# A change to a kernel

A Trainium2 kernel in raw Bass. Each change is traced through the code before it is run; then its result is given, and at the end why.

## The inputs

From the reference program:

~~~python
kernel_name = 'mk_flamingo_gated_d4_seqx_r8_63cf46'
~~~

The reference program's inputs, by name, type and shape:

~~~text
x: float32 [4, 256, 128]
ctx_1024: float32 [4, 1601, 128]
ctxb_2048x8: float32 [4, 1601, 8]
mask_1x1xSxS2_bk1: bool [1, 1, 256, 1601]
g_xattn: float32 [4]
g_ffn: float32 [4]
L0_xattn_Wq: float32 [128, 128]
L0_xattn_bq: float32 [128]
L0_xattn_Wk: float32 [128, 128]
L0_xattn_bk: float32 [128]
L0_xattn_Wv: float32 [128, 128]
L0_xattn_bv: float32 [128]
L0_xattn_Wo: float32 [128, 128]
L0_xattn_bo: float32 [128]
L0_ffn_W_fc: float32 [512, 128]
L0_ffn_ln_w: float32 [512]
L0_ffn_ln_b: float32 [512]
L0_ffn_W_proj: float32 [128, 512]
L1_xattn_q_w: float32 [128, 128]
L1_xattn_q_b: float32 [128]
L1_xattn_k_w: float32 [128, 128]
L1_xattn_k_b: float32 [128]
L1_xattn_v_w: float32 [128, 128]
L1_xattn_v_b: float32 [128]
L1_xattn_kg_w: float32 [128, 128]
L1_xattn_kg_b: float32 [128]
L1_xattn_vg_w: float32 [128, 128]
L1_xattn_vg_b: float32 [128]
L1_xattn_out_w: float32 [128, 128]
L1_xattn_out_b: float32 [128]
L1_xattn_gate: float32 []
L1_ffn_Wr: float32 [128, 8]
L1_ffn_W1: float32 [8, 128, 512]
L1_ffn_b1: float32 [8, 512]
L1_ffn_W2: float32 [8, 512, 128]
L1_ffn_b2: float32 [8, 128]
L2_xattn_wq: float32 [128, 128]
L2_xattn_wk: float32 [128, 128]
L2_xattn_wv: float32 [128, 128]
L2_xattn_wo: float32 [128, 128]
L2_ffn_w_freq_real: float32 [128, 128]
L2_ffn_w_freq_imag: float32 [128, 128]
L2_ffn_bias: float32 [128]
L3_xattn_Wq: float32 [128, 128]
L3_xattn_Wk: float32 [128, 128]
L3_xattn_Wv: float32 [128, 128]
L3_xattn_Wo: float32 [128, 128]
L3_ffn_gate_w: float32 [128, 8]
L3_ffn_gate_b: float32 [8]
L3_ffn_w1: float32 [8, 128, 256]
L3_ffn_b1: float32 [8, 256]
L3_ffn_w2: float32 [8, 256, 128]
L3_ffn_b2: float32 [8, 128]
~~~

## The kernel

This version passes the check below. Parts that the changes do not touch are left out, as marked.

~~~python
from contextlib import ExitStack
import concourse.bass as bass
from concourse import mybir
F32 = mybir.dt.float32
F16 = mybir.dt.float16
U8 = mybir.dt.uint8
ALU = mybir.AluOpType
ACT = mybir.ActivationFunctionType
AX = mybir.AxisListType
P = 128
B, S, D = 4, 256, 128
H, DH = 16, 8
S2 = 1601
TOK = B * S
LAYERS = 4
NT = TOK // P
QT = S // P
HG = 4
UNITS = B * H // HG
PAUSE = 2
PAIRS = HG // 2
R = 32
KQ = 3 * DH
# ... lines 24 to 30 left out
WSCALE = 256.0
FULL = S2 // P
TAIL = S2 - FULL * P
KT = FULL + 1
LKT = S // P
VW = D
E1, HID0, HID1, HID3 = 8, 512, 512, 256
# ... lines 38 to 43 left out
    banks = [f % size for f in range(n)]
# ... lines 45 to 47 left out
class Run:
    def __init__(self, index, layer, nk, mask, before):
        self.index, self.layer, self.nk, self.mask = index, layer, nk, mask
        self.ctx = {0: 0, 2: 1, 3: 2, 4: 3}.get(index)
        self.local = nk == S
        self.turn, self.ahead = (0, 5) if self.local else (3, 7)
# ... lines 54 to 61 left out
        self.banks = ring(2 * self.fills, 3)
# ... lines 63 to 66 left out
        self.fill0 = before.fill0 + UNITS * before.fills if before else 0
        self.step0 = before.step0 + UNITS * before.kt if before else 0
# ... lines 69 to 75 left out
    def rows(self, h):
        return slice(0, P) if self.local else slice(2 * R * h, 2 * R * h + 2 * R)
# ... lines 78 to 88 left out
    def use(self, n, k, first=False):
        return self.use0 + (k - (k > self.turn) if first else n * self.uses - 1 + k)
    def slot(self, par, k, first=False):
        return (k - (k > self.turn) if first else par + 1 + k) % 2
    def pieces(self, first=False):
        return [(k, None if k == self.turn else k - (k > self.turn)) for k in range(self.uses) if not (first and k == self.turn)]
def runs():
    out = []
    for layer, nk, mask in ((0, S2, False), (1, S, False), (1, S2, False), (2, S2, False), (3, S2, True)):
        out.append(Run(len(out), layer, nk, mask, out[-1] if out else None))
# ... lines 99 to 104 stand in the diff
FREE_UP, FREE_HID, FREE_ACC, FREE_W = 4, 3, 8, 4
ROUTE_V = [(3, 12, 0), (15, 24, 12)]
# ... lines 107 to 111 left out
SQ = {n: i for i, (n, _) in enumerate(SQUARE)}
# ... lines 113 to 120 left out
ZCOL = _at
# ... lines 122 to 127 left out
NROW = _at
WQ = ["L0_xattn_Wq", "L1_xattn_q_w", "L2_xattn_wq", "L3_xattn_Wq"]
WO = ["L0_xattn_Wo", "L1_xattn_out_w", "L2_xattn_wo", "L3_xattn_Wo"]
WK = ["L0_xattn_Wk", "L1_xattn_k_w", "L1_xattn_kg_w", "L2_xattn_wk", "L3_xattn_Wk"]
WV = ["L0_xattn_Wv", "L1_xattn_v_w", "L1_xattn_vg_w", "L2_xattn_wv", "L3_xattn_Wv"]
BQ = ["L0_xattn_bq", "L1_xattn_q_b", None, None]
BK = ["L0_xattn_bk", "L1_xattn_k_b", "L1_xattn_kg_b", None, None]
BV = ["L0_xattn_bv", "L1_xattn_v_b", "L1_xattn_vg_b", None, None]
BO = ["L0_xattn_bo", "L1_xattn_out_b", None, None]
def flamingo(nc, a, out):
    ctx = ExitStack()
    with ctx:
        def sb(name, shape, dt=F32):
            return ctx.enter_context(nc.sbuf_tensor(name, shape, dt))
        def sem(name):
            return ctx.enter_context(nc.semaphore(name))
# ... lines 144 to 153 left out
        rows = sb("rows", [1, NROW])
# ... lines 155 to 157 left out
        ctxT = sb("ctxT", [P, 2, S2])
        k1c = sb("k1c", [P, 2, S2 + 1], F16)
        k2c = sb("k2c", [P, 2, S2 + 1], F16)
        v_all = sb("v_all", [P, B, KT, VW])
# ... lines 162 to 166 left out
        q2c = sb("q2c", [P, TOK], F16)
        kp1 = [sb(f"kp1_{i}", [P, S2 + 1], F16) for i in range(2)]
        kp2 = [sb(f"kp2_{i}", [P, KT * P], F16) for i in range(2)]
        qp1 = [sb(f"qp1_{i}", [P, HG, S], F16) for i in range(2)]
        qp2 = [sb(f"qp2_{i}", [P, HG, S], F16) for i in range(2)]
        vg = [sb(f"vg_{i}", [P, KT, HG, R]) for i in range(2)]
        early_mem = [sb(f"early_{i}", [P, 2, HG, S]) for i in range(2)]
# ... lines 174 to 182 left out
        on_loc = sb("on_loc", [P, NT, D])
# ... lines 184 to 191 left out
        lgate = sb("lgate", [P, 3])
# ... lines 193 to 198 left out
        a12 = sb("a12", [P, 2, D])
# ... lines 200 to 227 left out
        maskX = wsq[:, 0:SQ["L3_xattn_Wq"], :].rearrange("p k d -> p (k d)").bitcast(F16)[:, 0:KT * S].rearrange(
            "p (k q) -> p k q", q=S)
        masked = [m.bitcast(F16)[:, 0:2 * (S2 // 4 + 1)].rearrange("p (z n) -> p z n", z=2)
                  for m in (wfcT[:, :], wprT[:, :, :].rearrange("p c d -> p (c d)"))]
# ... lines 232 to 245 stand in the diff
               for part in range(2)] for i in range(2)]
        ws = [[[free16[:, (16 + 4 * i + 2 * k + part) * 512:(17 + 4 * i + 2 * k + part) * 512] for part in range(2)]
# ... lines 248 to 253 stand in the diff
        pa = [ctx.enter_context(nc.psum_tensor(f"score_ring_{i}", [P, 2, 512], F32)) for i in range(2)]
        pe_ = [ctx.enter_context(nc.psum_tensor(f"exp_ring_{i}", [P, 512], F32)) for i in range(3)]
        po = ctx.enter_context(nc.psum_tensor("pv_bank", [P, 512], F32))
        PB = [pa[0][:, 0, :], pa[0][:, 1, :], pa[1][:, 0, :], pa[1][:, 1, :],
              pe_[0][:, :], pe_[1][:, :], pe_[2][:, :], po[:, :]]
        ctxT_d = dram("ctxT_d", [B, P, S2], F32)
        k_d = [dram(f"k_d{r.index}", [UNITS, P, r.nk], F16) for r in RUNS]
# ... lines 261 to 263 left out
        q_units = q_d.rearrange("(u i) n -> u (i n)", i=HG)[:, 0:P * HG * S].rearrange("u (p i q) -> u p i q", p=P, i=HG)
# ... lines 265 to 267 left out
        dconst = sem("dconst")
        padded0, padded, q_zero = sem("padded0"), sem("padded"), sem("q_zero")
        w_turned, w_kept = sem("w_turned"), sem("w_kept")
        prep_v = sem("prep_v")
        prep_a = sem("prep_a")
        prep_p = sem("prep_p")
        ctx_t, ctx_e = sem("ctx_t"), sem("ctx_e")
        prep_w, prep_p0, f_ve, f_rs, r_acc = [sem(n) for n in ("prep_w", "prep_p0", "f_ve", "f_rs", "r_acc")]
        ctx_in, ctx_out, c_ld, k_out, in1, in1x, in2, m_in, e_w = [
# ... lines 277 to 284 stand in the diff
        mask_t, mask_e, prep_m, mask_x = [sem(n) for n in ("mask_t", "mask_e", "prep_m", "mask_x")]
        fill, exped = sem("fill"), sem("exped")
        pv, o_ok, vg_ok = sem("pv"), sem("o_ok"), sem("vg_ok")
        o_t, o_rec, o_inv, o_n, o_add, on_t, on_e, y_ps, y_t, x_ok = [
            sem(n) for n in ("o_t", "o_rec", "o_inv", "o_n", "o_add", "on_t", "on_e", "y_ps", "y_t", "x_ok")]
        f_up, f_act, f_st0, f_st, f_n, f_t, f_ht, f_dn, f_x = [
            sem(n) for n in ("f_up", "f_act", "f_st0", "f_st", "f_n", "f_t", "f_ht", "f_dn", "f_x")]
        r_ps, r_v, r_a, r_ct, r_cc, r_b = [sem(n) for n in ("r_ps", "r_v", "r_a", "r_ct", "r_cc", "r_b")]
        e_up, e_act, e_dn, e_acc, e_b = [sem(n) for n in ("e_up", "e_act", "e_dn", "e_acc", "e_b")]
# ... lines 294 to 297 left out
        sq = lambda name: wsq[:, SQ[name], :]
        col = lambda name, k=0: cols[:, (COL[name] if name else ZCOL) + k:(COL[name] if name else ZCOL) + k + 1]
        row = lambda name, n: spread[:, ROW[name or "zero"]:ROW[name or "zero"] + n]
        def ln_at(layer, ffn):
            return 2 * layer + ffn
        def query_rows(b, part):
            heads = q_d[HG * 4 * b:HG * 4 * b + HG * 4, 0:R * HG * S].rearrange("u (r c) -> u r c", r=R)
            return heads[:, DH * part:DH * part + DH, 0:S]
        @block.sync
        def _(sp):
            sp.dma_start(x[:, :, :], a["x"].rearrange("b (t p) d -> p (b t) d", p=P)).then_inc(ld_x, 16)
            def ctx_load(b):
                if b >= 2:
                    sp.wait_ge(ctx_t, 4 * (b - 1))
                sp.dma_start(ctx_raw[:, b % 2, 0:FULL, :],
                             a["ctx_1024"][b, 0:FULL * P, :].rearrange("(t p) d -> p t d", p=P)
                             ).then_inc(ctx_in[b % 2], 16)
                sp.dma_start(ctx_raw[0:TAIL, b % 2, FULL, :], a["ctx_1024"][b, FULL * P:S2, :]
                             ).then_inc(ctx_in[b % 2], 16)
# ... lines 317 to 344 left out
            def split_rows(dst, b, part):
                v = dst[4 * b:4 * b + 4].rearrange("g (i r) n -> (g i) r n", r=R)
                return v[:, DH * part:DH * part + DH, :]
            def constant_rows(r):
                for b in range(B):
                    sp.dma_start(k_d[r.index][4 * b:4 * b + 4].rearrange("g (i r) n -> (g i) r n", r=R)[:, KQ:R, :],
# ... lines 351 to 399 stand in the diff
                sp.wait_ge(k_1, 4 * (n + 1))
                for part in (0, 2):
# ... lines 402 to 421 stand in the diff
            def loads_start(r):
                pass1(r, 0, 0)
# ... lines 424 to 429 stand in the diff
                    sp.sem_inc(passed_sp, 1)
                    sp.wait_ge(in2[par], IN_DMAS * (r.u0 + n - par + 2))
                    sp.sem_inc(passed_sp, 1)
                    if r.local:
                        sp.dma_start(qp2[par][KQ:KQ + 1, :, :], ms[par][:, :]).then_inc(m_in[par], 16)
                        return
                    for h in range(PAIRS):
                        lo = 2 * R * h + KQ
# ... lines 438 to 458 left out
            def experts(l, which, w_up_d, w_dn_d, hid):
                cc = hid // P
                with sp.Fori(0, E1 // 2) as t:
                    for k in range(2):
                        sp.wait_ge(e_w2, FREE_W - 2 + 2 * (E1 * which + 2 * t + k))
                        sp.dma_start(w_up[k][:, 0:hid], w_up_d[2 * t + k]).then_inc(e_w[k], 16)
# ... lines 465 to 481 stand in the diff
                    experts(l, 1, a["L3_ffn_w1"], a["L3_ffn_w2"], HID3)
            sp.wait_ge(x_ok, 2 * NT * LAYERS)
# ... lines 484 to 486 left out
        def _(pool):
# ... lines 488 to 520 left out
            def expert_bias(which, hid, bcol):
                cc = hid // P
                biases = cols[:, COL[bcol]:COL[bcol] + E1 * cc].rearrange("p (e c) -> p e c", c=cc)
                with pool.Fori(0, E1 // 2) as t:
                    for k in range(2):
# ... lines 526 to 528 left out
                        pool.sem_inc(passed_p, 1)
                        pool.tensor_scalar(wus[k][0][:, 0:hid], w_up[k][:, 0:hid], WSCALE, None, ALU.mult
# ... lines 531 to 536 stand in the diff
                    pool.wait_ge(lv_ok, NT)
                else:
                    pool.wait_ge(v_ok, 4 * B * (r.ctx + 1))
                def copy(b, g, par):
                    src = v[:, b, :, R * g:R * g + R].rearrange("p k (j d) -> p k j d", d=DH)
                    if r.layer == 0:
                        pool.tensor_tensor(vg[par][:, :, :, 0:DH], src,
                                           gate[:, b, :].unsqueeze(2).unsqueeze(3).broadcast_to([P, KT, HG, DH]),
                                           ALU.mult).then_inc(vg_ok, 1)
# ... lines 546 to 551 left out
                for g in range(2, 4):
                    pool.wait_ge(pv, FREE_PT + r.step0 + (g - 1) * r.kt)
                    copy(0, g, g % 2)
                with pool.Fori(1, B) as b:
                    for g in range(4):
                        pool.wait_ge(pv, FREE_PT + r.step0 + (4 * b + g - 1) * r.kt)
                        copy(b, g, g % 2)
# ... lines 559 to 571 stand in the diff
                    for r in RUNS[1:3]:
                        for b in range(B):
                            pool.dma_start(
                                k_d[r.index][4 * b:4 * b + 4].rearrange("g (i r) n -> (g i) r n", r=R)[:, KQ:R, :],
                                one16[:, 0:r.nk]).then_inc(padded, 16)
                    pool.wait_ge(prep_v, 3)
                for r in RUNS:
# ... lines 579 to 587 stand in the diff
                    for m in range(2):
                        half = slice(4 * m, 4 * m + 4)
                        pool.wait_ge(f_st, 4 * (m + 1))
                        pool.tensor_scalar(var_eps[:, half], mv[:, half, 1], LN_EPS, None, ALU.add
# ... lines 592 to 596 left out
        def _(act):
# ... lines 598 to 641 left out
            def ctx_turned(b):
                if b >= 2:
                    act.wait_ge(ctx_out[b % 2], 16 * (b // 2))
                for m in range(4):
                    k = min(4 * P, S2 - m * 4 * P)
                    act.wait_ge(ctx_t, 4 * b + m + 1)
                    act.activation(ctxT[:, b % 2, m * 4 * P:m * 4 * P + k], PB[4 + m][:, 0:k], ACT.Copy
                                   ).then_inc(ctx_e, 1)
            def normT(s):
# ... lines 651 to 656 stand in the diff
                for b in range(B):
                    n = B * g + b
                    if r.layer == 0:
                        if b == 2:
                            weights()
                        if b:
                            ctx_turned(b)
                    if n >= 2:
                        act.wait_ge(k_out[b % 2], 48 * (n // 2))
                    for c in range(4):
                        lo = c * w + min(c, 1)
                        act.wait_ge(k_ps, 4 * n + c + 1)
                        act.activation(k1c[:, b % 2, lo:lo + w + (c == 0)], PB[c][:, 0:w + (c == 0)], ACT.Identity,
                                       bias=col(BK[r.index])).then_inc(k_1, 1)
                    for c in range(0 if BV[r.index] else 4):
                        k = 4 if c < 3 else 1
                        pr = P if c < 3 else TAIL
                        act.wait_ge(v_ps, 4 * n + c + 1)
                        act.activation(v_all[0:pr, b, 4 * c:4 * c + k, :],
                                       PB[4 + c][0:pr, 0:k * VW].rearrange("p (k d) -> p k d", k=k), ACT.Copy
                                       ).then_inc(v_ok, 1)
            def q_split(l):
# ... lines 679 to 685 stand in the diff
                for m in range(2):
                    act.wait_ge(lk_ps, m + 1)
                    act.activation(lk1[:, m * 512:m * 512 + 512], PB[2 + m], ACT.Identity,
                                   bias=col(BK[LOCAL])).then_inc(lk_1, 1)
            def attention(r):
                def evac(n):
                    act.wait_ge(pv, FREE_PT + r.step0 + (n + 1) * r.kt)
                    act.activation(o_all[:, n, :], po[:, 0:S], ACT.Copy).then_inc(o_ok, 1)
# ... lines 694 to 710 left out
                unit(UNITS - 1, 1)
                evac(UNITS - 1)
            def post(l):
                for m in range(2):
# ... lines 715 to 720 stand in the diff
                for m in range(2):
                    for c in range(4):
                        act.wait_ge(f_t, 4 * m + c + 1)
                        act.activation(hT[m][:, c, :], PB[c], ACT.Identity, scale=col("L0_ffn_ln_w", c),
                                       bias=col("L0_ffn_ln_b", c)).then_inc(f_ht, 1)
            def route(which):
                for m in range(2):
# ... lines 728 to 733 stand in the diff
                    act.wait_ge(r_ct, 2 * which + m + 1)
                    act.activation(combT[:, m * 512:m * 512 + 512], PB[2 + m][0:E1, :], ACT.Copy).then_inc(r_cc, 1)
# ... lines 736 to 741 stand in the diff
                        for hf in range(2):
                            act.wait_ge(e_dn, FREE_HID + 2 * E1 * which + 2 * (2 * t + k) + hf - 1)
                            for c in range(cc):
                                act.wait_ge(e_up, up0 + (2 * t + k) * 2 * cc + hf * cc + c + 1)
                                act.activation(hT[hf][:, c, :], PB[(hf * cc + c) % 4], func,
                                               bias=b1_now[k][:, c:c + 1], scale=1.0 / WSCALE)
                                act.activation(hs[hf][0][:, c, :], PB[(hf * cc + c) % 4], func,
                                               bias=b1_now[k][:, c:c + 1], scale=1.0 / WSCALE).then_inc(e_act, 1)
            ctx_turned(0)
            spread_vectors()
            for l in range(LAYERS):
                normT(ln_at(l, 0))
# ... lines 754 to 769 stand in the diff
                if l == 3:
# ... lines 771 to 773 left out
        def _(dve):
            dve.memset(qp2[1][:, :, :], 0.0).then_inc(dconst, 1)
            dve.memset(cols_raw[:, :], 0.0).then_inc(dconst, 1)
            dve.memset(rows[0:1, :], 0.0).then_inc(dconst, 1)
# ... lines 778 to 838 left out
            def k_split(r):
                g = r.ctx
                w = S2 // 4
                for b in range(B):
                    n = B * g + b
                    if r.layer == 0 and b == 2:
                        weights()
                    if n >= 2:
                        dve.wait_ge(k_out[b % 2], 48 * (n // 2))
                    for c in range(4):
                        lo = c * w + min(c, 1)
                        hi = lo + w + (c == 0)
                        dve.wait_ge(k_1, 4 * n + c + 1)
                        dve.scalar_tensor_tensor(out=k2c[:, b % 2, lo:hi], in0=PB[c][:, 0:hi - lo],
                                                 scalar=col(BK[r.index]), in1=k1c[:, b % 2, lo:hi],
                                                 op0=ALU.add, op1=ALU.subtract).then_inc(k_2, 1)
                    for c in range(4 if BV[r.index] else 0):
                        k = 4 if c < 3 else 1
                        pr = P if c < 3 else TAIL
                        dve.wait_ge(v_ps, 4 * n + c + 1)
                        dve.tensor_tensor(v_all[0:pr, b, 4 * c:4 * c + k, :],
                                          PB[4 + c][0:pr, 0:k * VW].rearrange("p (k d) -> p k d", k=k),
                                          row(BV[r.index], D)[0:pr].unsqueeze(1).broadcast_to([pr, k, D]),
                                          ALU.add).then_inc(v_ok, 1)
# ... lines 863 to 888 left out
                def piece(n, par, k, j, first):
                    qt, ((i, c), _) = r.step(j)
                    w = r.chunks[c][1]
                    src = pa[r.slot(par, k, first)][:, :, 0:w]
                    dve.wait_ge(score, r.use(n, k, first) + 1)
                    if r.mask:
                        dve.wait_ge(score_free, r.use(n, k, first) + (k != r.turn + 1))
                        dve.sem_inc(passed, 1)
                        dve.tensor_tensor_reduce(
                            out=masked[j % 2][:, :, 0:w], in0=src,
                            in1=mask_add[:, qt, c:c + 2, 0:w],
                            scale=1.0, scalar=-3.0e38, op0=ALU.add, op1=ALU.max,
                            accum_out=mx[par][:, qt * HG + i, c // 2:c // 2 + 1]).then_inc(score_free, 1)
                    else:
                        dst = mx[par][:, qt * HG:qt * HG + HG, c].rearrange("p (z m) -> p z m", z=2)[:, :, i]
                        dve.tensor_reduce(dst, src, AX.X, ALU.max).then_inc(score_free, 1)
# ... lines 905 to 1078 left out
            def experts_out(which, s, gate_col, then):
                dve.wait_ge(e_acc, 8 + 4 * 2 * E1 * (which + 1))
                for m in range(2):
                    dve.scalar_tensor_tensor(out=x[:, 4 * m:4 * m + 4, :], in0=acc[:, 4 * m:4 * m + 4, :],
                                             scalar=tg[:, gate_col:gate_col + 1], in1=x[:, 4 * m:4 * m + 4, :],
                                             op0=ALU.mult, op1=ALU.add).then_inc(x_ok, 4)
# ... lines 1085 to 1089 left out
            for l in range(LAYERS):
                norm(ln_at(l, 0))
# ... lines 1092 to 1100 stand in the diff
                        heads_out(r)
                residual(n_res, 6, BO[l], l, y_ps, 2 * l, ln_at(l, 1))
                n_res += 1
                after = ln_at(l + 1, 0) if l + 1 < LAYERS else None
# ... lines 1105 to 1117 left out
        def _(pe):
# ... lines 1119 to 1187 left out
            def kv(r):
# ... lines 1189 to 1191 left out
                for b in range(B):
# ... lines 1193 to 1201 left out
                    for c in range(4):
# ... lines 1203 to 1205 left out
                        pe.matmul(PB[c][:, 0:w + (c == 0)], sq(WK[r.index]), ctxT[:, b % 2, lo:lo + w + (c == 0)],
                                  start=True, stop=True).then_inc(k_ps, 1)
                    for c in range(4):
                        if b:
                            pe.wait_ge(v_ok, 4 * (n - 1) + c + 1)
                        for k in range(4 * c, min(4 * c + 4, KT)):
                            pr = P if k < FULL else TAIL
                            ins = pe.matmul(PB[4 + c][0:pr, (k % 4) * VW:(k % 4) * VW + VW],
                                            ctxT[:, b % 2, k * P:k * P + pr], sq(WV[r.index]), start=True, stop=True)
# ... lines 1215 to 1220 stand in the diff
                    pe.matmul(PB[2 + m], sq(WQ[l]), xnT[:, m * 512:m * 512 + 512], start=True, stop=True
                              ).then_inc(q_ps, 1)
            def local_kv():
                pe.wait_ge(q_f, 4)
# ... lines 1225 to 1234 left out
            def attention(r):
# ... lines 1236 to 1241 left out
                def piece(n, par, k, first=False, half=0):
                    use, slot = r.use(n, k, first), r.slot(par, k, first)
                    if k == r.turn:
                        pe.wait_ge(m_ok, r.u0 + n)
                        turn(1 - par, slot, use)
                        return
                    j = k - (k > r.turn)
                    pe.wait_ge(score_free, use + FREE_SCORE - 1)
                    if j == 0:
                        pe.wait_ge(in1[par], IN_DMAS * (r.u0 + n - par + 2))
                        if r.mask:
                            pe.wait_ge(in1x[par], 2 * IN_DMAS * (n - par + 2))
                    qt, banks = r.step(j)
                    w = r.chunks[banks[0][1]][1]
                    if r.mask:
                        pe.sem_inc(passed_pe, 1)
                    for z in (half, 1 - half):
                        i, c = banks[z]
                        at, rows_ = r.chunks[c][0], r.rows(i // 2)
                        q_now, k_now = qp1[par], kp1[par]
                        if r.mask and z:
                            rows_, q_now, k_now = r.rows(1 - i // 2), qpx[par], kpx[par]
                        for t in range(2 if r.mask else 1):
                            q = slice(2 * R * t, 2 * R * t + 2 * R) if r.mask else slice(0, P)
                            ins = pe.matmul(pa[slot][q, z, 0:w],
                                            q_now[rows_, i, qt * P + q.start:qt * P + q.stop],
                                            k_now[rows_, at:at + w], start=True, stop=True)
                    ins.then_inc(score, 1)
# ... lines 1270 to 1309 left out
                def unit(n, par, prev=True, ahead="unit"):
# ... lines 1311 to 1318 left out
                    for s in range(r.kt):
# ... lines 1320 to 1336 left out
                        elif prev:
                            product(n - 1, 1 - par, r.kt + s - r.lag)
                        if ahead is None and s == r.kt // 2:
# ... lines 1340 to 1349 stand in the diff
                    unit(2 * t + 2, 0)
                unit(UNITS - 3, 1)
                unit(UNITS - 2, 0, ahead="rest")
                unit(UNITS - 1, 1, ahead=None)
# ... lines 1354 to 1406 left out
            def ffn2():
                for T in range(NT):
# ... lines 1409 to 1412 left out
                    if T % 4 == 3:
                        ins.then_inc(f_dn, 1)
            def route(which, l):
                for T in range(NT):
                    if T % 4 == 0:
                        pe.wait_ge(ln_xt, 2 * ln_at(l, 1) + T // 4 + 1)
# ... lines 1419 to 1424 stand in the diff
                    if T % 4 == 3:
# ... lines 1426 to 1432 left out
                        ins.then_inc(r_b, 1)
            def experts(which, hid):
# ... lines 1435 to 1440 stand in the diff
                    for c in range(cc):
                        pe.wait_ge(e_act, FREE_UP + act0 + e * 2 * cc + hf * cc + c - 3)
                        for i, (wp, xp) in enumerate(PRODUCTS):
# ... lines 1444 to 1471 left out
            for l in range(LAYERS):
                normT(ln_at(l, 0))
# ... lines 1474 to 1493 stand in the diff
_OUT = (B, S, D)
_NAMES = (["x", "ctx_1024", "ctxb_2048x8", "mask_1x1xSxS2_bk1"] + [n for n, _ in SQUARE] + [n for n, _ in COLS]
          + [n for n, _ in ROWS if n != "zero"]
# ... lines 1497 to 1516 left out
~~~

## The check

Each version is built for the chip and then run in the instruction-level simulator with its race detector on. The run must end, and the outputs must be finite and agree with the reference within bounds. A version can fail by a data race, a semaphore race, a deadlock, NaN or inf, wrong values, a read of memory that it has not written, or a refusal by the build. The simulator fills memory that was never written with NaN and refuses most reads of bytes that still belong to an earlier tile.

## Change 1, to the kernel above

~~~diff
--- before.py
+++ after.py
@@ -99,6 +99,20 @@
     return out
 RUNS = runs()
 LOCAL = 1
+LONG = [r for r in RUNS if not r.local]
+def kv_jobs():
+    keys = [("k", b, c) for b in range(B) for c in range(4)]
+    return keys, [("v", b, c) for b in (2, 3, 0, 1) for c in range(4)]
+KEY_JOBS, VALUE_JOBS = kv_jobs()
+AFTER_PROJECT, AFTER_FFN, AFTER_QUERIES = KEY_JOBS[0:4], KEY_JOBS[4:8], KEY_JOBS[8:16]
+VALUES_FIRST, VALUES_NEXT = 8, 2
+SCRATCH = 8
+def nth_v(g, b, c):
+    return 4 * B * g + (VALUE_JOBS.index(("v", b, c)) if g else 4 * b + c)
+def key_cols(c):
+    w = S2 // 4
+    lo = c * w + min(c, 1)
+    return lo, lo + w + (c == 0)
 IN_DMAS = 16 * 2 // 2
 DIAG = R * HG * S + S
 FREE_SCORE, FREE_EXP, FREE_PT, FREE_PV = 2, 5, 4, 1
@@ -232,14 +246,16 @@
         kpx = [m.bitcast(F16)[:, 0:S2] for m in (v_loc[:, :, :, :].rearrange("p b k d -> p (b k d)"),
                                                  on_loc[:, :, :].rearrange("p t d -> p (t d)"))]
         qpx = [m[:, :].bitcast(F16).rearrange("p (i q) -> p i q", q=S) for m in w_up]
+        scratch = [m[:, i, :, :].rearrange("p b q -> p (b q)")[:, 512 * h:512 * h + S2 // 4 + 1]
+                   for m in early_mem for i in range(2) for h in range(2)]
         ctx_raw = o_all[:, :, :].rearrange("p u q -> p (u q)")[:, 0:2 * KT * D].rearrange(
             "p (b k d) -> p b k d", b=2, d=D)
         mask8 = kp1[1][:, 0:S2].bitcast(U8).rearrange("p (t n) -> p t n", t=QT)
         wfc_raw = kp1[0][:, 0:2 * HID0].bitcast(F32).rearrange("p (c d) -> p c d", d=D)
         wpr_raw = kp2[0][:, 0:2 * HID0].bitcast(F32)
         gate_in = kp2[1][:, 0:2 * B * KT * 8].bitcast(F32).rearrange("p (b k c) -> p b k c", b=B, k=KT)
-        above, tied = [k2c[:, i, 0:2 * NT * E1 * E1].bitcast(F32).rearrange("p (t e j) -> p t e j", t=NT, e=E1)
-                       for i in range(2)]
+        above, tied = [m[:, 0:2 * NT * E1 * E1].bitcast(F32).rearrange("p (t e j) -> p t e j", t=NT, e=E1)
+                       for m in kp2]
         lk1, lk2 = [xn[:, 4 * i:4 * i + 4, :].rearrange("p t d -> p (t d)").bitcast(F16) for i in range(2)]
         free16 = v_all[:, :, :, :].rearrange("p b k d -> p (b k d)").bitcast(F16)
         hs = [[free16[:, (2 * i + part) * 4 * 512:(2 * i + part + 1) * 4 * 512].rearrange("p (c n) -> p c n", c=4)
@@ -248,6 +264,7 @@
                for k in range(2)] for i in range(2)]
         wus, wds = ws
         xs = [q1c, q2c]
+        vb_now = a12[:, 0, :]
         onT = qf
         acc = on
         ytmp = on_loc
@@ -277,8 +294,10 @@
             [sem(f"{n}_{i}") for i in range(2)] for n in ("ctx_in", "ctx_out", "c_ld", "k_out", "in1", "in1x", "in2", "m_in", "e_w")]
         ln_st, ln_mv, ln_ve, ln_rs, ln_xn, ln_t, ln_xt = [
             sem(n) for n in ("ln_st", "ln_mv", "ln_ve", "ln_rs", "ln_xn", "ln_t", "ln_xt")]
-        q_ps, q_f, q_1, q_2, q_out, q_out2 = [sem(n) for n in ("q_ps", "q_f", "q_1", "q_2", "q_out", "q_out2")]
-        k_ps, v_ps, k_1, k_2, v_ok = [sem(n) for n in ("k_ps", "v_ps", "k_1", "k_2", "v_ok")]
+        q_ps, q_f, q_1, q_2, q_b0, q_b0p, q_out, q_out2 = [
+            sem(n) for n in ("q_ps", "q_f", "q_1", "q_2", "q_b0", "q_b0p", "q_out", "q_out2")]
+        k_ps, v_ps, k_1, k_f, k_2, v_ok, vb_row, vb_add = [
+            sem(n) for n in ("k_ps", "v_ps", "k_1", "k_f", "k_2", "v_ok", "vb_row", "vb_add")]
         lk_ps, lk_1, lk_2, lk_out, lv_ok = [sem(n) for n in ("lk_ps", "lk_1", "lk_2", "lk_out", "lv_ok")]
         score, score_free = sem("score"), sem("score_free")
         mx_done, m_ok = sem("mx_done"), sem("m_ok")
@@ -351,49 +370,54 @@
                                  one16[:, 0:r.nk]).then_inc(padded0, 16)
             def k_prep(r):
                 g = r.ctx
-                if r.layer == 0:
-                    sp.wait_ge(dconst, 5)
-                    constant_rows(r)
-                    ctx_load(2)
-                else:
+                sp.wait_ge(dconst, 5)
+                constant_rows(r)
+                ctx_load(2)
+                q_store(0)
+                for b in range(B):
+                    sp.wait_ge(ctx_e, 4 * b + 4)
+                    sp.dma_start(ctxT_d[b], ctxT[:, b % 2, :]).then_inc(ctx_out[b % 2], 16)
+                    if b == 0:
+                        ctx_load(3)
+                    k_store(r, g, b)
+                    if b == 1:
+                        sp.wait_ge(q_out, 16 * 12)
+                        sp.wait_ge(padded0, 16 * B)
+                        sp.wait_ge(dconst, 9)
+                        sp.wait_ge(prep_w, 10)
+                        sp.wait_ge(prep_v, 10)
+                        sp.wait_ge(prep_m, QT)
+                        sp.wait_ge(k_out[0], 48 * (B // 2 * g + 1))
+                        loads_start(r)
+            def keys_early(r):
+                g = r.ctx
+                if g == 1:
                     for i in range(2):
                         sp.wait_ge(ctx_out[i], 16 * B // 2)
-                    c_load(r, g, 0)
-                    c_load(r, g, 1)
-                q_store(r.layer)
+                for b in range(2):
+                    sp.wait_ge(k_ps, 4 * B * g)
+                    sp.wait_ge(v_ps, 4 * B * g)
+                    c_load(b)
+                for b in range(2):
+                    sp.wait_ge(k_ps, 4 * (B * g + b + 1))
+                    c_load(b + 2)
+                    k_store(r, g, b)
+            def keys_late(r):
+                g = r.ctx
+                for b in range(2):
+                    sp.wait_ge(k_ps, 4 * (B * g + b + 3))
+                    sp.wait_ge(v_ps, nth_v(g, b + 2, 3) + 1)
+                    c_load(b)
+            def queries_out(r):
+                q_store(r.layer, (0,), q_b0)
                 if r.mask:
                     for i in range(2):
                         sp.dma_start(maskX[2 * R * i:2 * R * i + 2 * R, :, :],
                                      maskT[2 * R * (1 - i):2 * R * (1 - i) + 2 * R, :, :]).then_inc(mask_x, 16)
-                for b in range(B):
-                    if r.layer == 0:
-                        sp.wait_ge(ctx_e, 4 * b + 4)
-                        sp.dma_start(ctxT_d[b], ctxT[:, b % 2, :]).then_inc(ctx_out[b % 2], 16)
-                        if b == 0:
-                            ctx_load(3)
-                    elif b + 2 < B:
-                        c_load(r, g, b + 2)
-                    k_store(r, g, b)
-                    if b == 1:
-                        sp.wait_ge(q_out, 16 * (12 + 8 * r.layer))
-                        if r.layer:
-                            sp.wait_ge(q_out2, 16 * 4 * r.layer)
-                        if r.layer == 0:
-                            sp.wait_ge(padded0, 16 * B)
-                            sp.wait_ge(dconst, 9)
-                            sp.wait_ge(prep_w, 10)
-                            sp.wait_ge(prep_v, 10)
-                            sp.wait_ge(prep_m, QT)
-                        if r.layer == 1:
-                            sp.wait_ge(padded, 16 * B * 2)
-                            sp.wait_ge(lk_out, 16 * 12)
-                        else:
-                            sp.wait_ge(k_out[0], 48 * (B // 2 * g + 1))
-                        loads_start(RUNS[LOCAL] if r.layer == 1 else r)
-            def c_load(r, g, b):
-                n = B * g + b
-                sp.wait_ge(k_ps, 4 * (n - 1))
-                sp.wait_ge(v_ps, 4 * (n - 1))
+            def all_queries(l):
+                sp.wait_ge(q_out, 16 * (12 + 6 * l))
+                sp.wait_ge(q_out2, 16 * 3 * l)
+            def c_load(b):
                 sp.dma_start(ctxT[:, b % 2, :], ctxT_d[b]).then_inc(c_ld[b % 2], 16)
             def k_store(r, g, b):
                 n = B * g + b
@@ -402,20 +426,26 @@
                     sp.dma_start(split_rows(k_d[r.index], b, part), k1c[:, b % 2, 0:S2]).then_inc(k_out[b % 2], 16)
                 sp.wait_ge(k_2, 4 * (n + 1))
                 sp.dma_start(split_rows(k_d[r.index], b, 1), k2c[:, b % 2, 0:S2]).then_inc(k_out[b % 2], 16)
-            def q_store(l):
+            def q_store(l, batches=range(B), out_sem=q_out):
                 sp.wait_ge(q_2, 2 * (l + 1))
                 if l == 0:
                     sp.wait_ge(q_zero, 16)
-                for b in range(B):
+                for b in batches:
                     for part, src in ((0, q1c), (1, q1c), (2, q2c))[:2 if l else 3]:
-                        sp.dma_start(query_rows(b, part), src[:, b * S:b * S + S]).then_inc(q_out, 16)
-            def pass1(r, n, par):
-                sp.dma_start(kp1[par][:, 0:r.nk], k_d[r.index][n]).then_inc(in1[par], 16)
-                sp.dma_start(qp1[par][:, :, :], q_units[n]).then_inc(in1[par], 16)
-                if r.mask:
-                    for h in range(PAIRS):
-                        sp.dma_start(kpx[par][r.rows(1 - h), :], k_d[r.index][n, r.rows(h), :]).then_inc(in1x[par], 16)
-                        sp.dma_start(qpx[par][r.rows(1 - h), :, :], q_units[n, r.rows(h)]).then_inc(in1x[par], 16)
+                        sp.dma_start(query_rows(b, part), src[:, b * S:b * S + S]).then_inc(out_sem, 16)
+            def pass1(r, n, par, keys=True, queries=True):
+                if keys:
+                    sp.dma_start(kp1[par][:, 0:r.nk], k_d[r.index][n]).then_inc(in1[par], 16)
+                    if r.mask:
+                        for h in range(PAIRS):
+                            sp.dma_start(kpx[par][r.rows(1 - h), :], k_d[r.index][n, r.rows(h), :]
+                                         ).then_inc(in1x[par], 16)
+                if queries:
+                    sp.dma_start(qp1[par][:, :, :], q_units[n]).then_inc(in1[par], 16)
+                    if r.mask:
+                        for h in range(PAIRS):
+                            sp.dma_start(qpx[par][r.rows(1 - h), :, :], q_units[n, r.rows(h)]
+                                         ).then_inc(in1x[par], 16)
             def pass2(r, n, par):
                 sp.dma_start(kp2[par][:, 0:r.nk], k_d[r.index][n]).then_inc(in2[par], 16)
                 sp.dma_start(qp2[par][:, :, :], q_units[n]).then_inc(in2[par], 16)
@@ -424,6 +454,15 @@
                 pass1(r, 1, 1)
                 if r.u0:
                     sp.wait_ge(fill, r.fill0)
+                pass2(r, 0, 0)
+            def loads_after_queries(r):
+                sp.wait_ge(k_out[0], 48 * (B // 2 * r.ctx + 1))
+                pass1(r, 0, 0, queries=False)
+                sp.wait_ge(q_b0, 32 * r.layer)
+                sp.wait_ge(q_b0p, 16 * r.layer)
+                pass1(r, 0, 0, keys=False)
+                pass1(r, 1, 1)
+                sp.wait_ge(fill, r.fill0)
                 pass2(r, 0, 0)
             def loads(r):
                 def maxima(n, par):
@@ -465,17 +504,34 @@
                         sp.dma_start(w_dn[k][:, 0:cc, :],
                                      w_dn_d[2 * t + k].rearrange("(c p) d -> p c d", p=P)).then_inc(e_w[k], 16)
             for l in range(LAYERS):
-                for r in RUNS:
-                    if r.layer == l and not r.local:
-                        k_prep(r)
-                for r in RUNS:
-                    if r.layer == l:
-                        if not r.local:
-                            for i in range(2):
-                                sp.wait_ge(k_out[i], 48 * (B // 2) * (r.ctx + 1))
-                            if r.layer == 1:
-                                loads_start(r)
-                        loads(r)
+                r = LONG[l]
+                if l == 0:
+                    k_prep(r)
+                else:
+                    queries_out(r)
+                    if l > 1:
+                        loads_after_queries(r)
+                    q_store(l, range(1, B))
+                    for b in range(2, B):
+                        k_store(r, r.ctx, b)
+                    if l == 1:
+                        sp.wait_ge(q_b0, 32)
+                        sp.wait_ge(q_b0p, 16)
+                        all_queries(l)
+                        sp.wait_ge(padded, 16 * B * 2)
+                        sp.wait_ge(lk_out, 16 * 12)
+                        loads_start(RUNS[LOCAL])
+                        loads(RUNS[LOCAL])
+                for i in range(2):
+                    sp.wait_ge(k_out[i], 48 * (B // 2) * (r.ctx + 1))
+                if l == 1:
+                    loads_start(r)
+                if l:
+                    keys_late(r)
+                    all_queries(l)
+                loads(r)
+                if l + 1 < LAYERS:
+                    keys_early(LONG[l + 1])
                 if l == 1:
                     experts(l, 0, a["L1_ffn_W1"], a["L1_ffn_W2"], HID1)
                 if l == 3:
@@ -531,6 +587,17 @@
                                            ).then_inc(e_w1, 1)
                         pool.tensor_scalar(wds[k][0][:, 0:hid], w_dn[k][:, 0:cc, :].rearrange("p c d -> p (c d)"),
                                            WSCALE, None, ALU.mult).then_inc(e_w1, 1)
+            def key_seconds(r, jobs):
+                g = r.ctx
+                for job in jobs:
+                    _, b, c = job
+                    n, m, (lo, hi) = B * g + b, KEY_JOBS.index(job), key_cols(c)
+                    if c == 0:
+                        pool.wait_ge(k_out[b % 2], 48 * (n // 2))
+                    pool.wait_ge(k_1, 4 * n + c + 1)
+                    pool.wait_ge(k_f, len(KEY_JOBS) * (g - 1) + m + 1)
+                    pool.tensor_tensor(k2c[:, b % 2, lo:hi], scratch[m % SCRATCH][:, 0:hi - lo], k1c[:, b % 2, lo:hi],
+                                       ALU.subtract).then_inc(k_2, 1)
             def unit_v(r):
                 v = v_loc if r.local else v_all
                 if r.local:
@@ -559,13 +626,16 @@
             for l in range(LAYERS):
                 norm(ln_at(l, 0))
                 if l:
+                    key_seconds(LONG[l], AFTER_FFN if l != 2 else [])
                     pool.wait_ge(q_2, 2 * (l + 1))
                     for b in range(B):
                         pool.dma_start(
                             query_rows(b, 2),
-                            q2c[:, b * S:b * S + S]).then_inc(q_out2, 16)
+                            q2c[:, b * S:b * S + S]).then_inc(q_out2 if b else q_b0p, 16)
                 if l == 1:
                     local_store()
+                if l:
+                    key_seconds(LONG[l], AFTER_QUERIES)
                 if l == 0:
                     weights([w for w in enumerate(SQUARE) if w[1][1]])
                     pool.wait_ge(dconst, 5)
@@ -579,9 +649,17 @@
                     if r.layer == l:
                         unit_v(r)
                 if l == 1:
+                    pool.wait_ge(o_n, NT * 2)
+                    pool.tensor_scalar(vb_now, row(BV[2], D), lgate[:, 2:3], None, ALU.mult).then_inc(vb_row, 1)
+                    pool.wait_ge(vb_row, 1)
+                    pool.tensor_tensor(on_loc[:, :, :], on_loc[:, :, :], vb_now.unsqueeze(1).broadcast_to([P, NT, D]),
+                                       ALU.add).then_inc(vb_add, 1)
+                    pool.wait_ge(vb_add, 1)
                     pool.wait_ge(o_n, NT * 3)
                     pool.tensor_tensor(on[:, :, :], on[:, :, :], on_loc[:, :, :], ALU.add).then_inc(o_add, 1)
                 norm(ln_at(l, 1))
+                if l + 1 < LAYERS:
+                    key_seconds(LONG[l + 1], AFTER_PROJECT + (AFTER_FFN if l == 1 else []))
                 if l in (1, 3):
                     expert_bias(l // 2, HID1 if l == 1 else HID3, "L1_ffn_b1" if l == 1 else "L3_ffn_b1")
                 if l == 0:
@@ -651,6 +729,29 @@
                 for m in range(2):
                     act.wait_ge(ln_t, 2 * s + m + 1)
                     act.activation(xnT[:, m * 512:m * 512 + 512], PB[m], ACT.Copy).then_inc(ln_xt, 1)
+            def key_firsts(r, jobs, banks):
+                g = r.ctx
+                for at, job in enumerate(jobs):
+                    _, b, c = job
+                    n, m, (lo, hi), bank = B * g + b, KEY_JOBS.index(job), key_cols(c), PB[banks[at % 4]]
+                    if c == 0:
+                        act.wait_ge(k_out[b % 2], 48 * (n // 2))
+                    if m >= SCRATCH:
+                        act.wait_ge(k_2, 4 * B * g + m - SCRATCH + 1)
+                    act.wait_ge(k_ps, 4 * n + c + 1)
+                    act.activation(k1c[:, b % 2, lo:hi], bank[:, 0:hi - lo], ACT.Identity, bias=col(BK[r.index])
+                                   ).then_inc(k_1, 1)
+                    act.activation(scratch[m % SCRATCH][:, 0:hi - lo], bank[:, 0:hi - lo], ACT.Identity,
+                                   bias=col(BK[r.index])).then_inc(k_f, 1)
+            def values(r):
+                g = r.ctx
+                for at, (_, b, c) in enumerate(VALUE_JOBS):
+                    k = 4 if c < 3 else 1
+                    pr = P if c < 3 else TAIL
+                    act.wait_ge(v_ps, nth_v(g, b, c) + 1)
+                    act.activation(v_all[0:pr, b, 4 * c:4 * c + k, :],
+                                   PB[4 + at % 4][0:pr, 0:k * VW].rearrange("p (k d) -> p k d", k=k), ACT.Copy
+                                   ).then_inc(v_ok, 1)
             def k_split(r):
                 g = r.ctx
                 w = S2 // 4
@@ -679,7 +780,8 @@
                 for m in range(2):
                     act.wait_ge(q_f, 2 * l + m + 1)
                     if l:
-                        act.wait_ge(q_out, 16 * (12 + 8 * (l - 1)))
+                        act.wait_ge(q_out, 16 * (12 + 6 * (l - 1)))
+                        act.wait_ge(q_b0, 32 * (l - 1))
                     act.activation(q1c[:, m * 512:m * 512 + 512], qf[:, m * 512:m * 512 + 512], ACT.Copy
                                    ).then_inc(q_1, 1)
             def local_split():
@@ -715,6 +817,7 @@
                     act.wait_ge(on_t, 2 * l + m + 1)
                     act.activation(onT[:, m * 512:m * 512 + 512], PB[4 + m], ACT.Copy).then_inc(on_e, 1)
             def ffn0():
+                act.wait_ge(k_2, 4 * (B + 1))
                 for T in range(NT):
                     act.wait_ge(f_up, T + 1)
                     act.activation(h0[:, T, :], PB[2 + T % 4], ACT.Gelu).then_inc(f_act, 1)
@@ -728,6 +831,8 @@
                     sl = slice(m * 512, m * 512 + 512)
                     act.wait_ge(ln_xt, 2 * ln_at(2 * which + 1, 1) + m + 1)
                     act.activation(xs[0][:, sl], xnT[:, sl], ACT.Copy).then_inc(x_1, 1)
+                if which == 0:
+                    key_firsts(LONG[2], AFTER_FFN, (4, 5, 0, 1))
                 act.wait_ge(r_v, ROUTE_V[which][0])
                 act.activation(lex[:, :, :], lsh[:, :, :], ACT.Exp).then_inc(r_a, 1)
                 for m in range(2):
@@ -736,6 +841,8 @@
             def experts(which, hid, func):
                 cc = hid // P
                 up0 = which and 2 * E1 * (HID1 // P)
+                if which == 0:
+                    act.wait_ge(k_2, 4 * (2 * B + 2))
                 with act.Fori(0, E1 // 2) as t:
                     for k in range(2):
                         act.wait_ge(e_b, E1 * which + 2 * t + k + 1)
@@ -754,16 +861,27 @@
                 q_split(l)
                 if l == 1:
                     local_split()
-                for r in RUNS:
-                    if r.layer == l and not r.local:
-                        k_split(r)
+                if l == 0:
+                    k_split(LONG[0])
+                else:
+                    key_firsts(LONG[l], AFTER_QUERIES, (4, 5, 6, 7))
                 for r in RUNS:
                     if r.layer == l:
+                        if r.ctx:
+                            values(r)
+                        act.wait_ge(k_2, 4 * B * (l + 1))
                         attention(r)
                 post(l)
+                if l + 1 < LAYERS:
+                    act.wait_ge(pv, FREE_PT + LONG[l].step0 + UNITS * KT)
+                    key_firsts(LONG[l + 1], AFTER_PROJECT, (2, 3, 4, 5))
                 normT(ln_at(l, 1))
                 if l == 0:
                     ffn0()
+                if l in (0, 2):
+                    if l == 0:
+                        act.wait_ge(f_dn, 2)
+                    key_firsts(LONG[l + 1], AFTER_FFN, (2, 3, 4, 5))
                 if l == 1:
                     route(0)
                     experts(0, HID1, ACT.Gelu)
@@ -1092,9 +1210,8 @@
                 q_split(l)
                 if l == 1:
                     local_split()
-                for r in RUNS:
-                    if r.layer == l and not r.local:
-                        k_split(r)
+                if l == 0:
+                    k_split(LONG[0])
                 for r in RUNS:
                     if r.layer == l:
                         attention(r)
@@ -1215,6 +1332,31 @@
                         ins.then_inc(v_ps, 1)
                 pe.wait_ge(k_2, 4 * B * (g + 1))
                 pe.wait_ge(v_ok, 4 * B * (g + 1))
+            def keys_now(r, jobs, banks):
+                g = r.ctx
+                for at, job in enumerate(jobs):
+                    _, b, c = job
+                    n, (lo, hi) = B * g + b, key_cols(c)
+                    if c == 0:
+                        pe.wait_ge(c_ld[b % 2], 16 * (3 * (g - 1) + 1 + b // 2))
+                    if at >= 4:
+                        pe.wait_ge(k_f, len(KEY_JOBS) * (g - 1) + KEY_JOBS.index(job) - 3)
+                    pe.matmul(PB[banks[at % 4]][:, 0:hi - lo], sq(WK[r.index]), ctxT[:, b % 2, lo:hi],
+                              start=True, stop=True).then_inc(k_ps, 1)
+            def keys_kept(r, jobs):
+                pe.wait_ge(k_f, len(KEY_JOBS) * (r.ctx - 1) + KEY_JOBS.index(jobs[-1]) + 1)
+            def value_job(r, at):
+                g = r.ctx
+                _, b, c = VALUE_JOBS[at]
+                if c == 0:
+                    pe.wait_ge(c_ld[b % 2], 16 * (3 * (g - 1) + (2 if b >= 2 else 3)))
+                if at >= 4:
+                    pe.wait_ge(v_ok, 4 * B * g + at - 3)
+                for k in range(4 * c, min(4 * c + 4, KT)):
+                    pr = P if k < FULL else TAIL
+                    ins = pe.matmul(PB[4 + at % 4][0:pr, (k % 4) * VW:(k % 4) * VW + VW],
+                                    ctxT[:, b % 2, k * P:k * P + pr], sq(WV[r.index]), start=True, stop=True)
+                ins.then_inc(v_ps, 1)
             def queries(l):
                 for m in range(2):
                     pe.wait_ge(ln_xt, 2 * ln_at(l, 0) + m + 1)
@@ -1340,10 +1482,17 @@
                             heads_out(r, range(0, NT // 2))
                 if r.mask:
                     pe.wait_ge(mask_x, 32)
-                for k, _ in r.pieces(first=True):
-                    piece(0, 0, k, first=True)
-                for k in range(r.ahead):
-                    piece(1, 1, k)
+                given = 0
+                starts = [(0, k, True) for k, _ in r.pieces(first=True)] + [(1, k, False) for k in range(r.ahead)]
+                for at, (n, k, first) in enumerate(starts):
+                    if r.ctx and at % VALUES_NEXT == 0:
+                        upto = min(len(VALUE_JOBS), VALUES_FIRST + at)
+                        for i in range(given, upto):
+                            value_job(r, i)
+                        given = upto
+                    piece(n, n, k, first=first)
+                if r.ctx:
+                    pe.wait_ge(v_ok, 4 * B * (r.ctx + 1))
                 unit(0, 0, prev=False)
                 with pe.Fori(0, UNITS // 2 - 2) as t:
                     unit(2 * t + 1, 1)
@@ -1419,6 +1568,8 @@
                     ins = pe.matmul(PB[2][:, T * E1:T * E1 + E1], xnT[:, T * P:T * P + P], wr[:, which, :],
                                     start=True, stop=True)
                 ins.then_inc(r_ps, 1)
+                if which == 0:
+                    keys_now(LONG[2], AFTER_FFN, (4, 5, 0, 1))
                 pe.wait_ge(r_v, ROUTE_V[which][1])
                 for T in range(NT):
                     ins = pe.transpose(PB[2 + T // 4][0:E1, (T % 4) * P:(T % 4) * P + P], comb[:, T, :], ident[:, :])
@@ -1435,6 +1586,8 @@
                 cc = hid // P
                 act0 = which and 2 * E1 * (HID1 // P)
                 pe.wait_ge(x_2, 2 * which + 2)
+                if which == 0:
+                    keys_kept(LONG[2], AFTER_FFN)
                 def up(e, k, hf):
                     if hf == 0:
                         pe.wait_ge(e_w2, FREE_W + 2 * (E1 * which + e) + 2)
@@ -1474,20 +1627,30 @@
                 queries(l)
                 if l == 1:
                     local_kv()
-                for r in RUNS:
-                    if r.layer == l and not r.local:
-                        kv(r)
+                if l == 0:
+                    kv(LONG[0])
+                else:
+                    pe.wait_ge(q_f, 2 * (l + 1))
+                    keys_now(LONG[l], AFTER_QUERIES, (4, 5, 6, 7))
+                    keys_kept(LONG[l], AFTER_QUERIES)
                 for r in RUNS:
                     if r.layer == l:
                         attention(r)
                         heads_out(r, range(NT // 2, NT))
                         pe.wait_ge(o_n, NT * r.index + NT)
                 project(l)
+                if l + 1 < LAYERS:
+                    keys_now(LONG[l + 1], AFTER_PROJECT, (2, 3, 4, 5))
                 normT(ln_at(l, 1))
+                if l + 1 < LAYERS:
+                    keys_kept(LONG[l + 1], AFTER_PROJECT)
                 if l == 0:
                     ffn0()
                 if l == 2:
                     ffn2()
+                if l in (0, 2):
+                    keys_now(LONG[l + 1], AFTER_FFN, (2, 3, 4, 5))
+                    keys_kept(LONG[l + 1], AFTER_FFN)
                 if l in (1, 3):
                     route(l // 2, l)
                     experts(l // 2, HID1 if l == 1 else HID3)
~~~

### Trace

1. Hunks in order.
 - Helpers: `LONG`, `KEY_JOBS`, `VALUE_JOBS`, `nth_v`, `key_cols`.
 - Aliases: eight `scratch` views in `early_mem`; `above, tied` move from `k2c` to `kp2`; `vb_now` in `a12`.
 - Semaphores `q_b0, q_b0p, k_f, vb_row, vb_add`.
 - Sync queue: `k_prep` for layer 0 only, then `keys_early`, `keys_late`, `queries_out`, `all_queries`, `loads_after_queries`, split `pass1`.
 - Pool: `key_seconds`, the V-bias add on `on_loc`, `q_out2 if b else q_b0p`.
 - ScalarE: `key_firsts`, `values`, waits in `ffn0` and `experts`.
 - VectorE: `k_split` only in layer 0.
 - PE: `keys_now`, `keys_kept`, `value_job`, used in `route`, `attention` and the layer loop.

2. Shapes. `key_cols` gives [0,401), [401,801), [801,1201), [1201,1601). That is 401 fp32 columns at most, inside one 512-column bank. A scratch view is 401 of 512 columns, and `m[:, i, :, :]` holds 4*256 = 1024, so h = 0,1 fit. Two memories times two times two gives 8 = `SCRATCH`. `key_seconds` is a GpSimd subtract over SBUF only, with the PSUM read left to ScalarE; the Trainium skill's PSUM page forbids GpSimd there, so the split is legal.

3. Do `ctxT` loads and counts agree? Per g>=1, slot 0 receives b=0, b=2, b=0 and slot 1 b=1, b=3, b=1: three loads. Keys wait `16 * (3 * (g - 1) + 1 + b // 2)`: for g=1, 16 then 32. Values of b=2 wait 32, of b=0 wait 48. For g=3 the values of b=0 wait 144 = nine loads. The overwrite by b=2 waits `k_ps, 4 * (B * g + b + 1)`, so the key matmuls of b=0 have read. The third load waits the k_ps of b=2 and `nth_v(g, 2, 3) + 1` = 16g+4, the last value job of b=2. The next `keys_early` waits v_ps 16g. No read is overtaken.

4. Key order. `AFTER_PROJECT`, `AFTER_FFN`, `AFTER_QUERIES` are b=0, b=1, b=2..3 in sequence on PE, ScalarE and Pool. `k_f` for job m wants 16(g-1)+m+1 and only `key_firsts` raises it. Bank reuse at `at >= 4` wants 16(g-1)+m-3: for m=12, job 8 complete, same bank 4. Scratch reuse at m=8 waits k_2 16g+1, that is job 0's subtract; at m=15 it waits 16g+8, the end of AFTER_FFN. Pool reaches that before AFTER_QUERIES, so no cycle. k1c reuse by b=2 waits `48 * (n // 2)`: n=6 gives 144, the two stores of layer 0 and the store of b=0.

5. Can the sync queue hang in `keys_early`? It stores b=1, needing 4 more k_2. For g=1 and g=3 Pool gives them at the next layer's start, after a norm, which needs no sync-queue step from beyond that store. For g=2 the experts' weight loads follow that store, so the counts must come before the experts: Pool calls `AFTER_PROJECT + (AFTER_FFN if l == 1 else [])` ahead of `expert_bias`, and ScalarE runs AFTER_FFN in `route` before `r_v`. Layer 2's `[]` avoids repeating it. No cycle.

6. Query counts. Layer l>=1 gives q_b0 2*16 and q_out 3*2*16; `12 + 6 * l` fits: 18 DMAs after layer 1. q_out2 gets 3, q_b0p 1 per layer; waits are `16 * 3 * l`, `16 * layer`. `loads_after_queries` reads the queries of only units 0 and 1, which lie in batch 0's four units, after both q_b0 and q_b0p; `all_queries` precedes `loads(r)`. ScalarE's wait for q1c uses 6 per layer and q_b0. VectorE's q_split is left out; a wait there with an old count would stall, but none is printed.

7. `pass1` halves: in1 gets 16 for keys and 16 for queries; PE wants `IN_DMAS * (n - par + 2)` = 32 per unit. The masked in1x gets 64, wanted 64. Splitting changes no total. kpx[1] is `on_loc`, also ytmp, but loading follows layer 3's q_2, which follows layer 2's residual.

8. Do values deadlock with score pieces? Jobs 0..7 come before piece 0; they use b=2,3, loaded early. Then at=2 raises the count to 10 and at=8 to 16. A unit needs 4 heads * 2 query tiles * 4 chunks / 2 = 16 score pieces, so `starts` exceeds 8. Job 8 needs `keys_late`, whose v_ps wait is met by jobs 0..3. In layer 1, `loads_start(r)` waits for local fills, which precede this attention on PE. ScalarE runs all `values` after local attention. Banks 4..7 are emptied by `v_ok` before `unit(0, 0, prev=False)` fills the exp ring and pv bank.

9. Wait counts of values: `nth_v` for g>=1 places b=2 at 0..3 and b=0 at 8..11; ScalarE's 16g+at+1 matches PE. Reuse waits 16g+at-3, matching `PB[4 + at % 4]`. Pool's `unit_v` waits all 16, so the order b=2,3,0,1 does not expose unwritten v_all.

10. PSUM at the other key places. AFTER_PROJECT uses 2..5 while project's output is in 6,7 (`residual(n_res, 6, ...)`) and normT uses 0,1. The transpose copies of banks 4,5 feed the projection through onT. In `route`, banks 4,5,0,1 avoid bank 2 and the combT banks 2,3. `keys_kept` then precedes the expert up-products. AFTER_QUERIES in layer 1 takes 4..7 after `local_kv`, whose lv evacuation waits are left out; q_f alone would not cover them, but no printed line shows a collision. Likewise the ffn output banks are left out.

11. Scratch against neighbours. ScalarE waits the whole layer's pv before AFTER_PROJECT and waits k_2 4*B*(l+1) before attention. `ffn0` waits 20 = 16+4, `experts` 40 = 32+8, exactly the subtractions outstanding, and AFTER_FFN in layer 0 waits f_dn 2. Any alias of early_mem by the feed-forward tiles is therefore covered on ScalarE.

12. `above, tied` need 2*8*8*8 = 1024 fp16 columns; kp2 has 1664. Routing follows attention through x, and the next pass2 into kp2 follows q_2 of the next layer. Moving them frees k2c, which g=2 keys now write during routing.

13. V bias. Layer 0 still adds it on VectorE; runs 3 and 4 have None. Run 2 drops it from v_all. Softmax weights sum to one, so the bias may be added after normalisation: `row(BV[2], D)` times `lgate[:, 2:3]`, per token and column. Pool waits o_n 16, the end of run 1, before changing on_loc, and waits vb_row and vb_add across its own instructions. a12's other users and the meaning of lgate column 2 are left out; if a12 were read later as a weight, values would be wrong, but no line shows that.

14. Weighing: each printed counter and reuse closes, with no certain fault. The riskiest new access is the third `ctxT` load under running values, closed by `nth_v(g, b + 2, 3) + 1`. Residual doubt sits in a12 and in the left-out local_kv and VectorE query waits. The forecast is a pass.

Verdict before the run: it passes the check (chance of passing: 69 in 100).

### Result

The version passed the check.

## Why change 1 passed

A near version deadlocked:

~~~text
DeadlockException: Deadlock detected!
simulate(): machine quiescent with 11 timeline(s) still parked — deadlock:
  Core 0: PL waits for SP, SP waits for PL.
  The program has branches, so an instruction said to be still to come may never run.
  Core 0: PL is stuck at I-1561 (EventSemaphore, just before kernel.py:586): e_w_0 (Sem142) is 0 and must be >= 32. SP I-665 (DMACopy, kernel.py:503) would add 16, but comes 5 instructions after I-648, where SP is stuck; 3 more instructions would add to it.
[cut]
~~~

From that version to this one:

~~~diff
--- before.py
+++ after.py
@@ -627,5 +627,5 @@
                 norm(ln_at(l, 0))
                 if l:
-                    key_seconds(LONG[l], AFTER_FFN)
+                    key_seconds(LONG[l], AFTER_FFN if l != 2 else [])
                     pool.wait_ge(q_2, 2 * (l + 1))
                     for b in range(B):
@@ -660,5 +660,5 @@
                 norm(ln_at(l, 1))
                 if l + 1 < LAYERS:
-                    key_seconds(LONG[l + 1], AFTER_PROJECT)
+                    key_seconds(LONG[l + 1], AFTER_PROJECT + (AFTER_FFN if l == 1 else []))
                 if l in (1, 3):
                     expert_bias(l // 2, HID1 if l == 1 else HID3, "L1_ffn_b1" if l == 1 else "L3_ffn_b1")
~~~

The likeliest break is a circular wait around layer 1's experts. On the sync queue, `keys_early(LONG[l + 1])` runs before `experts(l, 0, ...)`. Inside it, `k_store(r, g, b)` for g=2, b=1 (n=9) waits `k_2, 4 * (n + 1)` = 40. The only printed source of the last four of those is Pool's `key_seconds` over `AFTER_FFN`. Pool itself then enters `expert_bias`, which needs the expert weights counted on `e_w`.

In this version Pool calls `key_seconds(LONG[l + 1], AFTER_PROJECT + (AFTER_FFN if l == 1 else []))` before `expert_bias`, so `k_2` reaches 40 first. ScalarE supplies `k_1` and `k_f` in `route`, ahead of `r_v`. `AFTER_FFN if l != 2 else []` keeps the jobs from running twice.

The near version ran only `AFTER_PROJECT` there and left `AFTER_FFN` to layer 2's start. Its message fits: PL is stuck with `e_w_0` at 0, needing 32, and SP's load I-665 stands behind I-648, where SP is stuck. The printed part does not name I-648's semaphore; `k_2` is likely, since only those Pool jobs moved.

The rule, from the code and the message: an in-order queue must supply what another queue needs before it waits for what that queue issues later.

The trace in hindsight. The forecast was right. Step 5 decided it: it names the store of b=1, the four missing `k_2` counts, the expert loads behind them and both changed Pool lines.

Step 7 misquotes the wait on `in1`: it says PE wants `IN_DMAS * (n - par + 2)`; the code has `IN_DMAS * (r.u0 + n - par + 2)`. The 32 per unit still holds. The other numbers recount correctly.

Step 8's count of 16 score pieces assumes four chunks, whose lines are left out. Steps 6, 10 and 13 rest partly on left-out lines: VectorE's query waits, the `lv` evacuation and other users of `a12`. The pass settles these doubts for the simulator; nothing here was run on a chip.

To carry over. When producer jobs are spread over phases of several in-order queues, check that each queue issues the counts another queue needs before it blocks on that queue's later work, here `k_2` before `e_w`.
